# A change to a kernel

A Trainium2 kernel in raw Bass. Each change is traced through the code before it is run; then its result is given, and at the end why.

## The inputs

From the reference program:

~~~python
kernel_name = 'mk_adaln_d2_jaxref_r8_3db664'
~~~

The reference program's inputs, by name, type and shape:

~~~text
L0_attn_x: float32 [32, 256, 128]
L0_attn_Wq: float32 [128, 128]
L0_attn_Wk: float32 [32, 128]
L0_attn_Wv: float32 [32, 128]
L0_attn_Wo: float32 [128, 128]
L0_attn_E: float32 [255, 8]
L0_ffn_Wg: float32 [16, 128]
L0_ffn_W1: float32 [16, 128, 128]
L0_ffn_b1: float32 [16, 128]
L0_ffn_W2: float32 [16, 128, 128]
L0_ffn_b2: float32 [16, 128]
L0_ffn_W3: float32 [16, 128, 128]
L0_ffn_b3: float32 [16, 128]
L0_c: float32 [32, 128]
L0_wmod: float32 [128, 768]
L1_attn_W_in: float32 [512, 128]
L1_attn_conv_w: float32 [256, 1, 4]
L1_attn_conv_b: float32 [256]
L1_attn_W_x: float32 [40, 256]
L1_attn_W_dt: float32 [256, 8]
L1_attn_b_dt: float32 [256]
L1_attn_A_log: float32 [256, 16]
L1_attn_D_param: float32 [256]
L1_attn_W_out: float32 [128, 256]
L1_ffn_weight: float32 [128, 128]
L1_ffn_aux_weight1: float32 [128, 128]
L1_ffn_aux_weight2: float32 [128, 128]
L1_ffn_bias: float32 [128]
L1_c: float32 [32, 128]
L1_wmod: float32 [128, 768]
~~~

## The kernel

This version passes the check below. Parts that the changes do not touch are left out, as marked.

~~~python
from contextlib import ExitStack
import concourse.bass as bass
from concourse import mybir
F32 = mybir.dt.float32
BF16 = mybir.dt.bfloat16
I32 = mybir.dt.int32
ALU = mybir.AluOpType
ACT = mybir.ActivationFunctionType
AX_X = mybir.AxisListType.X
P = 128
B, T, D = 32, 256, 128
PAIRS = B // 2
TOK = 2 * T
TILES = TOK // P
# ... lines 15 to 25 left out
ALL_CHUNKS = CHUNKS * PAIRS
ALL_GROUPS = GROUPS * PAIRS
# ... lines 28 to 31 left out
NE, NG, TOPK, TOPG, ROUTE_SCALE = 16, 4, 4, 2, 2.5
WROWS = 32
WB = 3
BPARTS = 3
DI, NH, NS, DTR, KC = 256, 2, 16, 8, 4
DC = 16
SG = 2
BATCHES = 32
HB = 6
RING = 4
# ... lines 42 to 48 stand in the diff
    ("wo_x", (P, G * D)), ("e_shift", (QB * HD, NB * T)), ("wg_t", (P, NE)), ("w1_t", (P, NE * P)),
    ("w3_t", (P, NE * P)), ("w2_t", (P, NE * P)), ("b1_r", (1, NE * P)), ("b3_c", (P, NE)), ("b2_r", (WROWS, D)),
    ("one_of", (BPARTS, BPARTS)), ("c_t", (P, 2 * B)), ("wmod", (P, 2 * 6 * D)), ("win_t", (P, 2 * DI)),
    ("conv_w", (P, NH * KC)), ("conv_b", (P, NH)), ("wx_bc", (P, NH * 2 * NS)), ("wx_dt", (DTR, DI)),
    ("wdt_t", (DTR, DI)), ("b_dt", (P, NH)), ("a_log", (P, FETCHES * SG)), ("d_par", (P, NH)),
    ("wout_t", (P, NH * D)), ("ffn_w_t", (P, D)), ("ffn_a1", (P, D)), ("ffn_a2", (P, D)), ("ffn_b", (P, 1)),
    ("ident", (P, P)), ("mask_d", (P, G * QB)), ("sel_r", (P, P)), ("tie", (P, NG * NG)), ("sel_d", (P, 2 * 32)),
]
def build(nc, dram, out, q_rows, w_rows_d, dt_rows, bc_rows):
    ctx = ExitStack()
    with ctx:
# ... lines 60 to 63 left out
        bank = [ctx.enter_context(nc.psum_tensor(f"bank{k}", [P, 512], F32)) for k in range(8)]
# ... lines 65 to 84 left out
        ident = sb("ident", [P, P])
# ... lines 86 to 96 left out
        w_sb = ke[96:128, 1536:2048]
# ... lines 98 to 105 left out
        x_a = sb("x_a", [P, TILES, D])
# ... lines 107 to 125 left out
        w_bc = sb("w_bc", [P, WB, TOK])
        y_b = sb("y_b", [P, TOK])
        xn_s = y_b[:, :].rearrange("p (t d) -> p t d", t=TILES)
        x_b = sb("x_b", [P, 2, TILES, D])
# ... lines 130 to 159 left out
        we = sb("we", [P, TILES, WROWS])
        def ln_buffers(name, xn, s_done):
            return dict(st=sb("st_" + name, [P, TILES, 6]), mv=sb("mv_" + name, [P, TILES, 2]), sd=sb("sd_" + name, [P, TILES]),
                        rstd=sb("rstd_" + name, [P, TILES]), nw=sb("nw_" + name, [P, TILES]), xn=xn,
                        s_st=sem(name + "_st"), s_mv=sem(name + "_mv"), s_nw=sem(name + "_nw"), s_rstd=sem(name + "_rstd"),
                        s_xn=sem(name + "_xn"), s_tr=sem(name + "_tr"), s_h=s_done)
        a_h, b_h, n_h, f_h = sem("a_h"), sem("b_h"), sem("n_h"), sem("f_h")
        LN_A = ln_buffers("a", xn_a, a_h)
        LN_B = ln_buffers("b", xn_b, b_h)
        LN_S = ln_buffers("n", xn_s, n_h)
        LN_F = ln_buffers("f", xn_f, f_h)
# ... lines 171 to 177 left out
        ffn_w_t, ffn_a1, ffn_a2, ffn_m1 = (x_b[:, 0, k, :] for k in range(4))
# ... lines 179 to 184 left out
        loads = [("wq_t", flat(wq_t)), ("wk_t", flat(wk_t)), ("wv_t", flat(wv_t)), ("c_t", c_t), ("wmod", wmod),
                 ("conv_w", flat(conv_w)), ("conv_b", flat(conv_b)), ("wx_dt", wx_dt), ("wdt_t", wdt_t), ("b_dt", flat(b_dt)),
                 ("a_log", flat(neg_a)), ("d_par", flat(d_par)), ("ffn_w_t", ffn_w_t), ("ffn_a1", ffn_a1),
                 ("ffn_a2", ffn_a2), ("ffn_b", flat(ffn_b)), ("ident", flat(ident))]
# ... lines 189 to 195 left out
        with nc.Block() as block:
# ... lines 197 to 201 left out
            def _(pool):
                nc.gpsimd.memset(we[:, :, :], 0.0)
# ... lines 204 to 220 left out
            def _(act):
# ... lines 222 to 225 left out
                for k in range(NH):
                    nc.scalar.activation(w_dtx[:, k, :], bank[1 + k][:, 0:DI], ACT.Copy)
                act.wait_ge(s_m1, 1)
                nc.scalar.activation(ffn_m1, bank[3][:, 0:D], ACT.Copy).then_inc(s_m1c, 1)
                act.wait_ge(s_wc, 1)
                nc.scalar.activation(ffn_w[:, :], bank[4][:, 0:D], ACT.Copy)
            @block.vector
            def _(dve):
                nc.vector.memset(ones, 1.0)
                dve.wait_ge(loaded, LOADED)
                nc.vector.tensor_scalar(conv_b[:, :], conv_b[:, :], 0.5, None, ALU.mult)
                dve.wait_ge(s_nega, 1)
                nc.vector.tensor_scalar(neg_a[:, :], neg_a[:, :], -1.0, None, ALU.mult)
                dve.wait_ge(s_mod, 1)
                n = 0
                for m in range(12):
# ... lines 242 to 246 left out
                    else:
                        nc.vector.tensor_scalar(sgn, src, 0.0, 2.0, ALU.is_ge, ALU.mult).then_inc(s_modv, 1)
                        nc.vector.tensor_scalar(mod[:, m, :], src, -1.0, None, ALU.mult).then_inc(s_modv, 1)
# ... lines 250 to 255 left out
                        nc.vector.scalar_tensor_tensor(mod[:, m, :], sgn, -1.0, mod[:, m, :], ALU.add, ALU.mult).then_inc(s_modv, 1)
# ... lines 257 to 260 left out
        q_out = sem("q_out")
# ... lines 262 to 264 left out
        a_s, a_max, a_exp, a_t, a_tc, a_pv, a_ao, a_inv, a_dg, a_r, a_on = (
            sem("a_" + n) for n in ("s", "max", "exp", "t", "tc", "pv", "ao", "inv", "dg", "r", "on"))
        a_wo, a_y, a_back, a_res = (sem("a_" + n) for n in ("wo", "y", "back", "res"))
        m_logit, m_exp, m_ch, m_wt, m_cp, m_out = (sem("m_" + n) for n in ("logit", "exp", "ch", "wt", "cp", "out"))
        m_in = [sem(f"m_in{k}") for k in range(WB)]
        m_g, m_t, m_a, m_u, m_b, m_p, m_w2 = (sem("m_" + n) for n in ("g", "t", "a", "u", "b", "p", "w2"))
        b_y, b_back, b_x = sem("b_y"), sem("b_back"), sem("b_x")
# ... lines 272 to 279 left out
        f_o, f_y, f_bk, f_x3, f_m, f_t, f_g, f_x = (sem("f_" + n) for n in ("o", "y", "bk", "x3", "m", "t", "g", "x"))
        o_out = [sem(f"o_out{k}") for k in range(2)]
        loaded_e, b2_done = sem("loaded_e"), sem("b2_done")
        def scale_of(m, p, b):
            return mod[:, m, 2 * p + b:2 * p + b + 1]
        def half(ap, b):
            return ap[:, b * T:(b + 1) * T]
        def tile(ap, t):
            return ap[:, t * P:(t + 1) * P]
# ... lines 289 to 297 stand in the diff
        def chunk_due(lag, st):
            n, rest = divmod(st - lag, 4)
            return n if rest == 0 and 0 <= n < ALL_CHUNKS else None
        def group_due(lag, st):
            n, rest = divmod(st - lag, GROUP_STEPS)
# ... lines 303 to 309 stand in the diff
            return (p, BATCH_AT.index(rest)) if rest in BATCH_AT and 0 <= p < PAIRS else None
        def groups_valued(st):
            return max(0, min(ALL_GROUPS, (st - 1 - VALUES) // GROUP_STEPS + 1))
        def ln_stats_vector(dve, L, x, p):
            if p:
                dve.wait_ge(L["s_xn"], p)
            for t in range(TILES):
                last = nc.vector.bn_stats(L["st"][:, t, :], x[:, t, :])
            last.then_inc(L["s_st"], 1)
            dve.wait_ge(L["s_st"], p + 1)
# ... lines 320 to 327 stand in the diff
            nc.gpsimd.tensor_scalar(v, L["mv"][:, :, 1], EPS, None, ALU.add).then_inc(L["s_nw"], 1)
            pool.wait_ge(L["s_nw"], n + 1)
            nc.gpsimd.tensor_scalar(y.bitcast(I32), v.bitcast(I32), -0.5, float(ROOT_SEED), ALU.mult, ALU.add).then_inc(L["s_nw"], 1)
            n += 2
            for k in range(ROOT_STEPS):
                pool.wait_ge(L["s_nw"], n)
                nc.gpsimd.tensor_tensor(t, v, y, ALU.mult).then_inc(L["s_nw"], 1)
                pool.wait_ge(L["s_nw"], n + 1)
                nc.gpsimd.tensor_tensor(t, t, y, ALU.mult).then_inc(L["s_nw"], 1)
# ... lines 337 to 361 stand in the diff
            for t in range(TILES):
                last = nc.tensor.transpose(tile(dst, t), L["xn"][:, t, :], ident[:, :])
            last.then_inc(L["s_tr"], 1)
        def ln_out_scalar(act, L, p, shift, scale, src, h):
            act.wait_ge(L["s_tr"], p + 1)
            for b in range(2):
                last = nc.scalar.activation(half(h, b), half(src, b), ACT.Identity, bias=scale_of(shift, p, b),
# ... lines 369 to 373 left out
            last.then_inc(done, 1)
        def back_tensor(y, dst, done):
            for t in range(TILES):
                last = nc.tensor.transpose(tile(dst, t), tile(y, t), ident[:, :])
            last.then_inc(done, 1)
        def a_turned_tensor(pe, p, st):
            if groups_valued(st):
# ... lines 381 to 389 stand in the diff
            ln_out_scalar(act, LN_A, p, SA, CA, bank[3], h_a)
        def a_keys_tensor(pe, p):
            pe.wait_ge(a_h, p + 1)
            nc.tensor.matmul(bank[3][96:128, :], wk_t[:, :], h_a[:, :], start=True, stop=True).then_inc(a_k, 1)
        def a_keys_scalar(act, p):
            act.wait_ge(a_k, p + 1)
            if p >= 2:
                for q in range(PIECES):
                    act.wait_ge(ke_in[q], 32 * (p - 1))
            nc.scalar.activation(k_t[p % 2], bank[3][96:128, :], ACT.Copy).then_inc(a_kc, 1)
# ... lines 400 to 404 left out
        def a_values_in_scalar(act, p):
# ... lines 406 to 408 left out
            nc.scalar.activation(v_s[:, p % 2, :, :], bank[3][:, 0:TILES * KROWS].rearrange("p (t c) -> p t c", t=TILES),
                                 ACT.Copy).then_inc(a_vc, 1)
# ... lines 411 to 415 left out
        def a_query_scalar(act, p):
            act.wait_ge(a_q, p + 1)
            nc.scalar.activation(q_tok[:, :, :], tokens(bank[3]), ACT.Copy, scale=(1.0 / HD) ** 0.5).then_inc(a_qc, 1)
        def a_store_sync(sp, p):
# ... lines 420 to 424 left out
            sp.dma_start(q_rows.rearrange("(t q) c -> q t c", q=P), q_tok[:, :, :]).then_inc(q_out, 16)
        def a_scatter_sync(sp, p, b, k):
            sp.wait_ge(q_out, 16 * (p + 1))
# ... lines 428 to 477 left out
        def a_turn_tensor(pe, n):
# ... lines 479 to 481 left out
            for kh in range(2):
                for k in range(2):
                    last = nc.tensor.transpose(tile(bank[2], 2 * kh + k), probs[:, n % 2, k, kh * P:(kh + 1) * P], ident[:, :])
            last.then_inc(a_t, 1)
        def a_turn_scalar(act, n):
# ... lines 487 to 490 left out
            nc.scalar.activation(probs_t[:, :, i0:i0 + 2, :].rearrange("p k i c -> p k (i c)"),
                                 bank[2][:, :].rearrange("p (k c) -> p k c", k=2), ACT.Copy).then_inc(a_tc, 1)
        def a_values_tensor(pe, n):
            p, g = divmod(n, GROUPS)
            pe.wait_ge(a_tc, CPG * (n + 1))
            if n:
                pe.wait_ge(a_on, n)
            if g == 0:
# ... lines 499 to 511 stand in the diff
                    last = nc.tensor.matmul(
                        bank[3][32 * r:32 * r + 32, :].rearrange("p (i g a) -> p i g a", g=G, a=QB),
                        v_s[:, p % 2, 2 * (g // 2) + kh, :], pt[:, kh, :, :, :, r], start=(kh == 0), stop=(kh == 1))
            last.then_inc(a_pv, 1)
        def a_values_scalar(act, n):
            act.wait_ge(a_pv, n + 1)
            if n:
                act.wait_ge(a_on, n)
            nc.scalar.activation(ao_raw[:, :], bank[3][:, :], ACT.Copy).then_inc(a_ao, 1)
        def a_inverse_vector(dve, n):
# ... lines 522 to 527 left out
            nc.vector.tensor_tensor(dg[:, :, :], rinv[:, cols].unsqueeze(2).broadcast_to([P, BPG, G * QB]),
                                    mask_d[:, :].unsqueeze(1).broadcast_to([P, BPG, G * QB]), ALU.mult).then_inc(a_dg, 1)
# ... lines 530 to 534 left out
        def a_scale_vector(dve, n):
            dve.wait_ge(a_r, n + 1)
            if n >= 2 and n % 2 == 0:
                dve.wait_ge(a_wo, n // 2)
            cols = slice(BPG * (n % 2), BPG * (n % 2 + 1))
            nc.vector.tensor_tensor(ao[:, cols, :, :].rearrange("p i g a -> p (i g a)"), ao_raw[:, :], bank[3][:, :],
# ... lines 541 to 546 stand in the diff
            last.then_inc(a_wo, 1)
        def a_out_scalar(act, p, b):
            act.wait_ge(a_wo, 2 * p + b + 1)
            nc.scalar.activation(half(y_a, b), half(bank[3], b), ACT.Identity, bias=0.0, scale=scale_of(GA, p, b)).then_inc(a_y, 1)
        def a_back_tensor(pe, p):
            pe.wait_ge(a_y, 2 * p + 2)
            back_tensor(y_a, bank[3], a_back)
        def a_end_vector(dve, p):
            dve.wait_ge(a_back, p + 1)
            dve.wait_ge(xr_in, 16 * (p + 1))
            if p >= 2:
                dve.wait_ge(b_x, p - 1)
            nc.vector.tensor_tensor(x1[:, p % 2, :, :], x_res[:, :, :], tokens(bank[3]), ALU.add).then_inc(a_res, 1)
        def b_stats_vector(dve, p):
            dve.wait_ge(a_res, p + 1)
            ln_stats_vector(dve, LN_B, x1[:, p % 2, :, :], p)
        def b_turned_tensor(pe, p):
            pe.wait_ge(a_res, p + 1)
            ln_tensor(pe, LN_B, bank[3], p)
        def b_norm_scalar(act, p):
            act.wait_ge(a_back, p + 1)
            ln_norm_scalar(act, LN_B, x1[:, p % 2, :, :], p)
        def b_turned_scalar(act, p):
            if p >= 2:
                act.wait_ge(m_u, NE * (p - 1))
            ln_out_scalar(act, LN_B, p, SB, CB, bank[3], h_b[:, p % 2, :])
# ... lines 573 to 577 left out
        def m_logits_scalar(act, p):
            act.wait_ge(m_logit, p + 1)
            if p:
                act.wait_ge(m_ch, ROUTE_STEPS * p)
            nc.scalar.activation(gate[:, :, :].rearrange("p t e -> p (t e)"), bank[3][:, 0:TILES * NE], ACT.Exp,
                                 scale=-1.0).then_inc(m_exp, 1)
        def m_route_vector(dve, p, k):
# ... lines 585 to 588 left out
            if ROUTE_STEPS * p + k:
                dve.wait_ge(m_ch, ROUTE_STEPS * p + k)
# ... lines 591 to 606 left out
            elif k == 4:
                nc.vector.tensor_tensor(ties[:, :, :, :].rearrange(flat_g), ties[:, :, :, :].rearrange(flat_g),
                                        tie[:, :].unsqueeze(1).broadcast_to([P, TILES, NG * NG]), ALU.mult).then_inc(m_ch, 1)
# ... lines 610 to 615 left out
            elif k == 8:
                nc.vector.tensor_tensor(masked[:, :, :].rearrange(flat_e, g=NG), score[:, :, :].rearrange(flat_e, g=NG), open_,
                                        ALU.mult).then_inc(m_ch, 1)
# ... lines 619 to 634 left out
            elif k == 14:
                nc.vector.scalar_tensor_tensor(equal[:, :, :], prefix[:, :, :], TOPK + 0.5, equal[:, :, :], ALU.is_lt,
                                               ALU.mult).then_inc(m_ch, 1)
            elif k == 15:
                nc.vector.tensor_tensor(picked[:, :, :], picked[:, :, :], equal[:, :, :], ALU.add).then_inc(m_ch, 1)
            elif k == 16:
                nc.vector.tensor_tensor(picked[:, :, :], picked[:, :, :], score[:, :, :], ALU.mult).then_inc(m_ch, 1)
            elif k == 17:
                nc.vector.tensor_reduce(few[:, :], picked[:, :, :], AX_X, ALU.add).then_inc(m_ch, 1)
            elif k == 18:
                nc.vector.reciprocal(few[:, :], few[:, :]).then_inc(m_ch, 1)
            elif k == 19:
# ... lines 647 to 665 stand in the diff
                for k in range(WB):
                    sp.wait_ge(m_in[k], 16 * len(range(k, NE * p, WB)))
            sp.dma_start(w_rows_d, w_sb[0:NE, :]).then_inc(m_out, 16)
        def m_fetch_sync(sp, p, e):
            n = NE * p + e
            if e == 0:
                sp.wait_ge(m_out, 16 * (p + 1))
            if n >= WB:
                sp.wait_ge(m_p, n - WB + 1)
# ... lines 675 to 689 stand in the diff
            nc.tensor.matmul(bank[4][:, :], w1_t[:, e, :], h_b[:, p % 2, :], start=False, stop=True).then_inc(m_g, 1)
        def m_tanh_scalar(act, p, e):
            n = NE * p + e
            act.wait_ge(m_g, n + 1)
            if n >= 2:
                act.wait_ge(m_a, n - 1)
            nc.scalar.activation(th[:, n % 2, :], bank[4][:, :], ACT.Tanh, scale=0.5).then_inc(m_t, 1)
        def m_silu_vector(dve, p, e):
            n = NE * p + e
            dve.wait_ge(m_t, n + 1)
            if n >= 3:
                dve.wait_ge(m_w2, n - 2)
            nc.vector.scalar_tensor_tensor(zh[:, n % 3, :], th[:, n % 2, :], 1.0, bank[4][:, :], ALU.add, ALU.mult).then_inc(m_a, 1)
# ... lines 703 to 705 left out
        def m_up_vector(dve, p, e):
# ... lines 707 to 709 left out
            nc.vector.scalar_tensor_tensor(zh[:, n % 3, :], bank[4][:, :], b3_c[:, e:e + 1], zh[:, n % 3, :],
                                           ALU.add, ALU.mult).then_inc(m_b, 1)
        def m_weigh_gpsimd(pool, p, e):
            n = NE * p + e
            pool.wait_ge(m_b, n + 1)
            pool.wait_ge(m_in[n % WB], 16 * (n // WB + 1))
            nc.gpsimd.tensor_tensor(zh[:, n % 3, :], zh[:, n % 3, :], w_bc[:, n % WB, :], ALU.mult).then_inc(m_p, 1)
        def m_down_tensor(pe, p, e):
            n = NE * p + e
            pe.wait_ge(m_p, n + 1)
            nc.tensor.matmul(bank[5][:, :], w2_t[:, e, :], zh[:, n % 3, :], start=False, stop=(e == NE - 1)).then_inc(m_w2, 1)
        def m_end_scalar(act, p):
            act.wait_ge(m_w2, NE * (p + 1))
# ... lines 723 to 729 stand in the diff
            if p >= 2:
                dve.wait_ge(o_out[p % 2], 16 * (p // 2))
            nc.vector.tensor_tensor(x_b[:, p % 2, :, :], x1[:, p % 2, :, :], tokens(bank[4]), ALU.add).then_inc(b_x, 1)
        def s_stats_vector(dve, p):
            dve.wait_ge(b_x, p + 1)
            ln_stats_vector(dve, LN_S, x_b[:, p % 2, :, :], p)
        def s_norm_scalar(act, p):
            act.wait_ge(b_back, p + 1)
# ... lines 738 to 743 stand in the diff
                act.wait_ge(s_dbx, BATCHES * p)
                act.wait_ge(s_da, BATCHES * p)
            ln_out_scalar(act, LN_S, p, 6 + SA, 6 + CA, bank[4], h_s)
        def s_in_x_tensor(pe, p, h):
            pe.wait_ge(n_h, p + 1)
            if h:
# ... lines 750 to 759 left out
        def s_conv_vector(dve, p, h, back):
            a, x = (ap.rearrange("p (b t) -> p b t", b=2) for ap in (acc[:, h, :], bank[6][:, :]))
            if back == 0:
# ... lines 763 to 765 left out
                nc.vector.tensor_scalar(a, x, conv_w[:, h, KC - 1:KC], None, ALU.mult).then_inc(s_cv, 1)
            elif back < KC:
                dve.wait_ge(s_cv, KC * (2 * p + h) + back)
                nc.vector.scalar_tensor_tensor(a[:, :, back:], x[:, :, 0:T - back], conv_w[:, h, KC - 1 - back:KC - back],
                                               a[:, :, back:], ALU.mult, ALU.add).then_inc(s_cv, 1)
            else:
                dve.wait_ge(s_cv, KC * (2 * p + h + 1))
                nc.vector.tensor_scalar(act_z[:, h, :], acc[:, h, :], 0.5, conv_b[:, h:h + 1], ALU.mult, ALU.add).then_inc(s_cz, 1)
# ... lines 774 to 776 left out
        def s_silu_vector(dve, p, h):
# ... lines 778 to 781 left out
            nc.vector.scalar_tensor_tensor(x_conv[:, h, :], act_t[:, h, :], 1.0, act_z[:, h, :], ALU.add, ALU.mult).then_inc(s_xc, 1)
# ... lines 783 to 787 left out
        def s_zgate_vector(dve, p, h):
# ... lines 789 to 791 left out
            nc.vector.scalar_tensor_tensor(z_gate[:, h, :], gz_t[:, h, :], 1.0, bank[7][:, :], ALU.add, ALU.mult).then_inc(s_zg, 1)
# ... lines 793 to 811 left out
        def s_rows_scalar(act, p):
# ... lines 813 to 815 left out
            nc.scalar.activation(bc_sb, bank[6][96:128, :], ACT.Copy).then_inc(s_bcc, 1)
# ... lines 817 to 822 left out
        def s_soft_vector(dve, p, k):
# ... lines 824 to 828 left out
            elif k == 1:
                nc.vector.scalar_tensor_tensor(sp_u[:, :, :], sp_u[:, :, :], 1.0, sp_e[:, :, :], ALU.subtract,
                                               ALU.subtract).then_inc(s_spv, 1)
            elif k == 2:
                dve.wait_ge(s_spr, NH * (p + 1))
                nc.vector.tensor_tensor(sp_r[:, :, :], sp_r[:, :, :], sp_u[:, :, :], ALU.subtract).then_inc(s_spv, 1)
            else:
# ... lines 836 to 839 left out
                else:
                    dve.wait_ge(s_dt, 4 * p + 2 * h + 1)
                    nc.vector.tensor_tensor(dt_x[:, h, :], dt_s[:, h, :], x_conv[:, h, :], ALU.mult).then_inc(s_dt, 1)
# ... lines 843 to 858 left out
        def s_rows_in_sync(sp, p):
            sp.wait_ge(bc_out, 16 * (p + 1))
            for k in range(2 * SG):
                sp.dma_start(bc[:, k, :], bc_rows[8 * k:8 * k + 8, :].unsqueeze(1).broadcast_to([8, DC, TOK])).then_inc(bc_in, 16)
# ... lines 863 to 894 left out
        def s_input_gpsimd(pool, p, m):
# ... lines 896 to 903 left out
            nc.gpsimd.tensor_tensor(hb[at % HB], ring[n % RING][:, 1, :], bc[:, s, :], ALU.mult).then_inc(s_dbx, 1)
        def s_scan_vector(dve, p, m):
# ... lines 906 to 908 left out
            nc.vector.tensor_tensor_scan(hb[at % HB], bank[6][:, :], hb[at % HB], 0.0, ALU.mult, ALU.add).then_inc(s_h, 1)
        def s_read_gpsimd(pool, p, m):
            at = BATCHES * p + m
            pool.wait_ge(s_h, at + 1)
            nc.gpsimd.tensor_tensor(hb[at % HB], hb[at % HB], bc[:, SG + batch(m)[2], :], ALU.mult).then_inc(s_hc, 1)
# ... lines 914 to 925 left out
        def s_end_vector(dve, p, h):
            dve.wait_ge(s_y, BATCHES // 2 * p + BATCHES // 4 * (h + 1))
            nc.vector.scalar_tensor_tensor(z_gate[:, h, :], z_gate[:, h, :], 0.5, bank[7][:, :], ALU.mult, ALU.mult).then_inc(s_g, 1)
            dve.wait_ge(s_g, 2 * p + h + 1)
            nc.vector.scalar_tensor_tensor(z_gate[:, h, :], x_conv[:, h, :], d_par[:, h:h + 1], z_gate[:, h, :],
                                           ALU.mult, ALU.add).then_inc(s_yv, 1)
# ... lines 932 to 936 left out
        def f_out_scalar(act, p):
            act.wait_ge(f_o, p + 1)
            if p:
                act.wait_ge(f_bk, 2 * p)
            gate_scalar(bank[7], y_f, p, 6 + GA, f_y)
        def f_back_tensor(pe, p, st):
# ... lines 943 to 949 stand in the diff
            nc.vector.tensor_tensor(x_b[:, p % 2, :, :], x_b[:, p % 2, :, :], tokens(bank[3]), ALU.add).then_inc(f_x3, 1)
# ... lines 951 to 959 stand in the diff
                act.wait_ge(f_m, p)
            ln_out_scalar(act, LN_F, p, 6 + SB, 6 + CB, bank[3], h_f)
        def f_mix_tensor(pe, p):
            pe.wait_ge(f_h, p + 1)
            nc.tensor.matmul(bank[3][:, :], ffn_w[:, :], h_f[:, :], start=True, stop=True).then_inc(f_m, 1)
        def f_mix_scalar(act, p):
            act.wait_ge(f_m, p + 1)
            nc.scalar.activation(y_f[:, :], bank[3][:, :], ACT.Tanh, bias=ffn_b[:, :]).then_inc(f_t, 1)
            act.wait_ge(f_t, p + 1)
# ... lines 969 to 976 stand in the diff
            nc.vector.tensor_tensor(x_b[:, p % 2, :, :], x_b[:, p % 2, :, :], tokens(bank[3]), ALU.add).then_inc(f_x, 1)
        def f_store_sync(sp, p):
            sp.wait_ge(f_x, p + 1)
            sp.dma_start(out[p].rearrange("(t q) d -> q t d", q=P), x_b[:, p % 2, :, :]).then_inc(o_out[p % 2], 16)
        def step_sync(sp, st):
            p = due(-96, st)
            if p is not None:
                if p:
                    sp.wait_ge(a_xn, p)
                sp.dma_start(x_a[:, :, :], x_pair(p)).then_inc(xa_in, 16)
# ... lines 987 to 996 left out
            if p is not None:
                a_store_sync(sp, p)
            for b, k, at in ((0, 0, -22), (0, 1, 4), (1, 0, 37), (1, 1, 69)):
                p = due(at, st)
                if p is not None:
                    a_scatter_sync(sp, p, b, k)
# ... lines 1003 to 1026 stand in the diff
            at = batch_due(1, st)
            if at is not None and at[1] % 4 >= 2:
# ... lines 1029 to 1035 stand in the diff
            n = chunk_due(0, st)
            if n is not None:
# ... lines 1038 to 1051 stand in the diff
                a_turn_tensor(pe, n)
            n = group_due(VALUES, st)
            if n is not None:
                a_values_tensor(pe, n)
            n = group_due(41, st)
            if n is not None:
                a_inverse_tensor(pe, n)
# ... lines 1059 to 1063 left out
                a_turned_tensor(pe, p, st)
            p = due(-40, st)
            if p is not None:
                a_keys_tensor(pe, p)
            p = due(-36, st)
            if p is not None:
                a_values_in_tensor(pe, p)
# ... lines 1071 to 1128 stand in the diff
                s_decay_scalar(act, *at)
            at = expert_due(1, st)
            if at is not None:
                m_tanh_scalar(act, *at)
            n = chunk_due(8, st)
            if n is not None:
                a_turn_scalar(act, n)
            n = chunk_due(2, st)
            if n is not None:
                a_exp_scalar(act, n)
# ... lines 1139 to 1144 stand in the diff
            p = due(-38, st)
            if p is not None:
                a_keys_scalar(act, p)
            p = due(-34, st)
            if p is not None:
                a_values_in_scalar(act, p)
# ... lines 1151 to 1209 stand in the diff
            at = batch_due(1, st)
            if at is not None:
                s_scan_vector(dve, *at)
            n = chunk_due(1, st)
            if n is not None:
                a_max_vector(dve, n)
            at = expert_due(4, st)
            if at is not None:
                m_up_vector(dve, *at)
            at = expert_due(2, st)
# ... lines 1220 to 1223 left out
                a_inverse_vector(dve, n)
            n = group_due(43, st)
            if n is not None:
                a_scale_vector(dve, n)
            p = due(-76, st)
            if p is not None:
                dve.wait_ge(xa_in, 16 * (p + 1))
# ... lines 1231 to 1287 stand in the diff
            at = batch_due(3, st)
            if at is not None:
                s_read_gpsimd(pool, *at)
            at = expert_due(6, st)
            if at is not None:
                m_weigh_gpsimd(pool, *at)
            at = batch_due(-3, st)
            if at is not None:
                s_input_gpsimd(pool, *at)
# ... lines 1297 to 1320 stand in the diff
            dve.wait_ge(b1_step, 1)
            nc.vector.tensor_tensor(b1_f, b1_f, b1_p, ALU.subtract).then_inc(b1_step, 1)
            dve.wait_ge(b1_step, 2)
            nc.vector.tensor_copy(b1_m, b1_f).then_inc(b1_step, 1)
            dve.wait_ge(b1_step, 3)
            nc.vector.tensor_tensor(b1_f, b1_f, b1_m, ALU.subtract).then_inc(b1_step, 1)
            dve.wait_ge(b1_step, 4)
            nc.vector.tensor_copy(b1_l, b1_f).then_inc(b1_step, 1)
            dve.wait_ge(b1_step, 5)
            for k, part in enumerate((b1_p, b1_m, b1_l)):
                nc.vector.tensor_scalar(part, part, one_of[:, k:k + 1], None, ALU.mult).then_inc(b1_step, 1)
# ... lines 1332 to 1336 left out
        a_xn = LN_A["s_xn"]
        with nc.Block() as block:
            @block.sync
            def _(sp):
                for st in range(FIRST, LAST + 1):
# ... lines 1342 to 1349 left out
                sp.wait_ge(o_out[0], 16 * (PAIRS // 2))
                sp.wait_ge(o_out[1], 16 * (PAIRS // 2))
            @block.gpsimd
            def _(pool):
                for st in range(FIRST, LAST + 1):
                    step_gpsimd(pool, st)
            @block.tensor
            def _(pe):
                for st in range(FIRST, LAST + 1):
# ... lines 1359 to 1365 left out
            def _(act):
                for st in range(FIRST, LAST + 1):
                    step_scalar(act, st)
            @block.vector
            def _(dve):
                for st in range(FIRST, LAST + 1):
                    if st == 0:
                        dve.wait_ge(loaded_e, 16 * EARLY)
                    if st == 160:
                        dve.wait_ge(loaded_late, 16 * (len(late_loads) - EARLY))
                        nc.vector.tensor_scalar(b2_r, b2_r, 2.0, None, ALU.mult).then_inc(b2_done, 1)
                    step_vector(dve, st)
def kernel(**inputs):
# ... lines 1379 to 1395 left out
    b2 = np.zeros((WROWS, D), one)
# ... lines 1397 to 1405 left out
    arrays = {
# ... lines 1407 to 1417 left out
        "ffn_a2": f["L1_ffn_aux_weight2"], "ffn_b": f["L1_ffn_bias"][:, None], "ident": np.eye(P, dtype=one),
# ... lines 1419 to 1426 left out
    out = nc.dram_tensor("out", (PAIRS, TOK, D), F32, kind="ExternalOutput").ap()
# ... lines 1428 to 1434 left out
~~~

## The check

Each version is built for the chip and then run in the instruction-level simulator with its race detector on. The run must end, and the outputs must be finite and agree with the reference within bounds. A version can fail by a data race, a semaphore race, a deadlock, NaN or inf, wrong values, a read of memory that it has not written, or a refusal by the build. The simulator fills memory that was never written with NaN and refuses most reads of bytes that still belong to an earlier tile.

## Change 1, to the kernel above

~~~diff
--- before.py
+++ after.py
@@ -42,7 +42,7 @@
 FETCHES = DI // DC
 ROOT_SEED = 0x5F3759DF
 ROOT_STEPS = 3
-ROOT_MARKS = 1 + 4 * ROOT_STEPS
+ROOT_MARKS = 3 + 4 * ROOT_STEPS
 SA, CA, GA, SB, CB, GB = range(6)
 IN_SHAPES = [
     ("x", (PAIRS, TOK, D)), ("wq_t", (P, P)), ("wk_t", (P, KROWS)), ("wv_t", (P, KROWS)),
@@ -289,9 +289,10 @@
         def tokens(ap):
             return ap.rearrange("p (t d) -> p t d", t=TILES)
         STEPS = 4 * CHUNKS
-        EXPERT, SCAN, ROUTE_STEPS = 192, 352, 21
+        ROUTE_STEPS, ROUTE, EXPERT, EVERY = 21, 164, 192, 8
+        IN_X, SCAN, END, TURNED_S = 345, 384, 482, 3
         GROUP_STEPS, VALUES = 4 * CPG, 37
-        FIRST, LAST = -100, STEPS * (PAIRS - 1) + 510
+        FIRST, LAST = -100, STEPS * (PAIRS - 1) + 534
         def due(at, st):
             p, rest = divmod(st - at, STEPS)
             return p if rest == 0 and 0 <= p < PAIRS else None
@@ -303,7 +304,7 @@
             return n if rest == 0 and 0 <= n < ALL_GROUPS else None
         def expert_due(lag, st):
             p, rest = divmod(st - EXPERT - lag, STEPS)
-            return (p, rest // 6) if rest % 6 == 0 and rest // 6 < NE and 0 <= p < PAIRS else None
+            return (p, rest // EVERY) if rest % EVERY == 0 and 0 <= p < PAIRS else None
         BATCH_AT = [21 * m // 8 for m in range(BATCHES)]
         def batch_due(lag, st):
             p, rest = divmod(st - SCAN - lag, STEPS)
@@ -320,8 +321,8 @@
             for t in range(TILES):
                 last = nc.vector.bn_aggr(L["mv"][:, t, :], L["st"][:, t, :])
             last.then_inc(L["s_mv"], 1)
-        def ln_root_gpsimd(pool, L, p, offset=False):
-            v, y, t, n = L["sd"][:, :], L["rstd"][:, :], L["nw"][:, :], (ROOT_MARKS + 2 * offset) * p
+        def ln_root_gpsimd(pool, L, p):
+            v, y, t, n = L["sd"][:, :], L["rstd"][:, :], L["nw"][:, :], ROOT_MARKS * p
             pool.wait_ge(L["s_mv"], p + 1)
             if p:
                 pool.wait_ge(L["s_xn"], p)
@@ -337,25 +338,17 @@
                 pool.wait_ge(L["s_nw"], n + 2)
                 nc.gpsimd.tensor_scalar(t, t, -0.5, 1.5, ALU.mult, ALU.add).then_inc(L["s_nw"], 1)
                 pool.wait_ge(L["s_nw"], n + 3)
-                last = k == ROOT_STEPS - 1 and not offset
-                nc.gpsimd.tensor_tensor(y, y, t, ALU.mult).then_inc(L["s_rstd"] if last else L["s_nw"], 1)
+                nc.gpsimd.tensor_tensor(y, y, t, ALU.mult).then_inc(L["s_nw"], 1)
                 n += 4
-            if offset:
-                pool.wait_ge(L["s_nw"], n)
-                nc.gpsimd.tensor_tensor(t, y, L["mv"][:, :, 0], ALU.mult).then_inc(L["s_nw"], 1)
-                pool.wait_ge(L["s_nw"], n + 1)
-                nc.gpsimd.tensor_scalar(t, t, -1.0, None, ALU.mult).then_inc(L["s_rstd"], 1)
+            pool.wait_ge(L["s_nw"], n)
+            nc.gpsimd.tensor_tensor(t, y, L["mv"][:, :, 0], ALU.mult).then_inc(L["s_nw"], 1)
+            pool.wait_ge(L["s_nw"], n + 1)
+            nc.gpsimd.tensor_scalar(t, t, -1.0, None, ALU.mult).then_inc(L["s_rstd"], 1)
         def ln_norm_scalar(act, L, x, p):
             act.wait_ge(L["s_rstd"], p + 1)
             for t in range(TILES):
                 last = nc.scalar.activation(L["xn"][:, t, :], x[:, t, :], ACT.Identity, bias=L["nw"][:, t:t + 1],
                                             scale=L["rstd"][:, t:t + 1])
-            last.then_inc(L["s_xn"], 1)
-        def ln_norm_gpsimd(pool, L, x, p):
-            pool.wait_ge(L["s_rstd"], p + 1)
-            for t in range(TILES):
-                last = nc.gpsimd.tensor_scalar(L["xn"][:, t, :], x[:, t, :], L["mv"][:, t, 0:1], L["rstd"][:, t:t + 1],
-                                               ALU.subtract, ALU.mult)
             last.then_inc(L["s_xn"], 1)
         def ln_tensor(pe, L, dst, p):
             pe.wait_ge(L["s_xn"], p + 1)
@@ -381,9 +374,11 @@
                 pe.wait_ge(a_on, groups_valued(st))
             if p:
                 pe.wait_ge(a_y, 2 * p - 1)
-            if p >= 4:
-                pe.wait_ge(f_x3, p - 3)
             ln_tensor(pe, LN_A, bank[3], p)
+        def a_norm_scalar(act, p):
+            if p:
+                act.wait_ge(q_out, 16 * p)
+            ln_norm_scalar(act, LN_A, x_a, p)
         def a_turned_scalar(act, p):
             if p:
                 act.wait_ge(a_q, p)
@@ -499,13 +494,13 @@
                 pe.wait_ge(a_vc, p + 1)
                 if p:
                     pe.wait_ge(m_exp, p)
+            if g == 1 and p:
+                pe.wait_ge(m_cp, p)
             if g == 2:
                 pe.wait_ge(a_qc, min(p + 2, PAIRS))
                 pe.wait_ge(a_y, 2 * p + 1)
-                if p >= 3:
-                    pe.wait_ge(f_x3, p - 2)
             if g == 3 and p >= 3:
-                pe.wait_ge(f_x, p - 2)
+                pe.wait_ge(f_t, p - 2)
             pt = probs_t[:, :, :, :].rearrange("p k i (a g r) -> p k i g a r", g=G, r=H // G)
             for kh in range(2):
                 for r in range(H // G):
@@ -541,6 +536,8 @@
                                     ALU.mult).then_inc(a_on, 1)
         def a_out_tensor(pe, p, b):
             pe.wait_ge(a_on, GROUPS * p + 2 * (b + 1))
+            if b and p >= 2:
+                pe.wait_ge(f_x, p - 1)
             for g in range(G):
                 last = nc.tensor.matmul(half(bank[3], b).rearrange("p (i a) -> p i a", a=QB), wo_x[:, g, :], ao[:, :, g, :],
                                         start=(g == 0), stop=(g == G - 1))
@@ -647,19 +644,19 @@
                 nc.vector.tensor_scalar(few[:, :], few[:, :], 0.5 * ROUTE_SCALE, None, ALU.mult).then_inc(m_ch, 1)
             else:
                 nc.vector.tensor_tensor(we[:, :, 0:NE], picked[:, :, :], few_e, ALU.mult).then_inc(m_ch, 1)
-        def m_weights_tensor(pe, p):
+        def m_weights_tensor(pe, p, st):
             pe.wait_ge(m_ch, ROUTE_STEPS * (p + 1))
-            if p:
-                pe.wait_ge(b_y, p)
+            if groups_valued(st):
+                pe.wait_ge(a_on, groups_valued(st))
             for t in range(TILES):
-                last = nc.tensor.transpose(tile(bank[5], t)[0:WROWS, :], we[:, t, :], ident[:, :])
+                last = nc.tensor.transpose(tile(bank[3], t)[0:WROWS, :], we[:, t, :], ident[:, :])
             last.then_inc(m_wt, 1)
         def m_weights_scalar(act, p):
             act.wait_ge(m_wt, p + 1)
             if p:
-                act.wait_ge(m_w2, NE * p)
+                act.wait_ge(m_w2, NE * (p - 1) + 1)
                 act.wait_ge(m_out, 16 * p)
-            nc.scalar.activation(w_sb, bank[5][0:WROWS, :], ACT.Copy).then_inc(m_cp, 1)
+            nc.scalar.activation(w_sb, bank[3][0:WROWS, :], ACT.Copy).then_inc(m_cp, 1)
         def m_store_sync(sp, p):
             sp.wait_ge(m_cp, p + 1)
             if p:
@@ -675,15 +672,19 @@
             sp.dma_start(w_bc[:, n % WB, :], w_rows_d[e:e + 1, :].broadcast_to([P, TOK])).then_inc(m_in[n % WB], 16)
         def m_bias_tensor(pe, p):
             pe.wait_ge(m_cp, p + 1)
-            if p == 0:
+            if p:
+                pe.wait_ge(b_y, p)
+            else:
                 pe.wait_ge(b2_done, 1)
             nc.tensor.matmul(bank[5][:, :], b2_r, w_sb, start=True, stop=False)
         def m_gate_tensor(pe, p, e):
             n = NE * p + e
             if e == 0:
                 pe.wait_ge(b_h, p + 1)
-                if p:
-                    pe.wait_ge(n_h, p)
+            if e == 1 and p:
+                pe.wait_ge(b_x, p)
+            if e == TURNED_S and p:
+                pe.wait_ge(n_h, p)
             if n:
                 pe.wait_ge(m_b, n)
             nc.tensor.matmul(bank[4][:, :], b1_p[:, e * P:(e + 1) * P], ones, start=True, stop=False)
@@ -723,7 +724,7 @@
             gate_scalar(bank[5], y_b, p, GB, b_y)
         def m_back_tensor(pe, p):
             pe.wait_ge(b_y, p + 1)
-            pe.wait_ge(m_b, NE * (p + 1))
+            pe.wait_ge(m_b, min(NE * (p + 1) + 1, NE * PAIRS))
             back_tensor(y_b, bank[4], b_back)
         def m_end_vector(dve, p):
             dve.wait_ge(b_back, p + 1)
@@ -738,6 +739,7 @@
             ln_norm_scalar(act, LN_S, x_b[:, p % 2, :, :], p)
         def s_turned_tensor(pe, p):
             pe.wait_ge(b_x, p + 1)
+            pe.wait_ge(m_b, min(NE * (p + 1) + TURNED_S, NE * PAIRS))
             ln_tensor(pe, LN_S, bank[4], p)
         def s_turned_scalar(act, p):
             if p:
@@ -943,7 +945,6 @@
             pe.wait_ge(f_y, p + 1)
             if groups_valued(st):
                 pe.wait_ge(a_on, groups_valued(st))
-            pe.wait_ge(a_y, min(2 * (p + 3) + 1, 2 * PAIRS))
             back_tensor(y_f, bank[3], f_bk)
         def f_res_vector(dve, p):
             dve.wait_ge(f_bk, 2 * p + 1)
@@ -951,9 +952,11 @@
         def f_stats_vector(dve, p):
             dve.wait_ge(f_x3, p + 1)
             ln_stats_vector(dve, LN_F, x_b[:, p % 2, :, :], p)
-        def f_turned_tensor(pe, p, st):
-            if groups_valued(st):
-                pe.wait_ge(a_on, groups_valued(st))
+        def f_norm_scalar(act, p):
+            act.wait_ge(f_bk, 2 * p + 1)
+            ln_norm_scalar(act, LN_F, x_b[:, p % 2, :, :], p)
+        def f_turned_tensor(pe, p):
+            pe.wait_ge(f_x3, p + 1)
             ln_tensor(pe, LN_F, bank[3], p)
         def f_turned_scalar(act, p):
             if p:
@@ -969,8 +972,10 @@
             for b in range(2):
                 last = nc.scalar.activation(half(y_f, b), half(y_f, b), ACT.Identity, bias=0.0, scale=scale_of(6 + GB, p, b))
             last.then_inc(f_g, 1)
-        def f_end_tensor(pe, p):
+        def f_end_tensor(pe, p, st):
             pe.wait_ge(f_g, p + 1)
+            if groups_valued(st):
+                pe.wait_ge(a_on, groups_valued(st))
             back_tensor(y_f, bank[3], f_bk)
         def f_end_vector(dve, p):
             dve.wait_ge(f_bk, 2 * p + 2)
@@ -1003,24 +1008,20 @@
             p = due(181, st)
             if p is not None:
                 m_store_sync(sp, p)
-            p = due(184, st)
-            if p is not None:
-                for e in range(WB):
-                    m_fetch_sync(sp, p, e)
-            at = expert_due(8, st)
-            if at is not None and at[1] + WB < NE:
-                m_fetch_sync(sp, at[0], at[1] + WB)
-            p = due(332, st)
+            at = expert_due(-8, st)
+            if at is not None:
+                m_fetch_sync(sp, *at)
+            p = due(IN_X + 21, st)
             if p is not None:
                 s_rows_sync(sp, p)
+            p = due(IN_X + 23, st)
+            if p is not None:
+                s_rows_in_sync(sp, p)
             for h in range(NH):
-                p = due(336 + 2 * h, st)
+                p = due(IN_X + 25 + 2 * h, st)
                 if p is not None:
                     s_store_sync(sp, p, h)
-            p = due(339, st)
-            if p is not None:
-                s_rows_in_sync(sp, p)
-            p = due(340, st)
+            p = due(IN_X + 28, st)
             if p is not None:
                 for n in range(RING):
                     s_fetch_sync(sp, p, n)
@@ -1029,7 +1030,7 @@
                 n = batch(at[1])[0] + RING
                 if n < FETCHES:
                     s_fetch_sync(sp, at[0], n)
-            p = due(506, st)
+            p = due(END + 44, st)
             if p is not None:
                 f_store_sync(sp, p)
         def step_tensor(pe, st):
@@ -1038,14 +1039,14 @@
                 a_scores_tensor(pe, n)
             at = expert_due(0, st)
             if at is not None:
-                if at[1] == 0:
-                    m_bias_tensor(pe, at[0])
                 m_gate_tensor(pe, *at)
             at = expert_due(3, st)
             if at is not None:
                 m_up_tensor(pe, *at)
             at = expert_due(9, st)
             if at is not None:
+                if at[1] == 0:
+                    m_bias_tensor(pe, at[0])
                 m_down_tensor(pe, *at)
             n = chunk_due(7, st)
             if n is not None:
@@ -1071,58 +1072,58 @@
             p = due(-32, st)
             if p is not None:
                 a_query_tensor(pe, p)
-            for b, at in ((0, 76), (1, 140)):
+            p = due(524, st)
+            if p is not None:
+                f_end_tensor(pe, p, st)
+            for b, at in ((0, 76), (1, 142)):
                 p = due(at, st)
                 if p is not None:
                     a_out_tensor(pe, p, b)
-            p = due(144, st)
+            p = due(146, st)
             if p is not None:
                 a_back_tensor(pe, p)
-            p = due(156, st)
+            p = due(157, st)
             if p is not None:
                 b_turned_tensor(pe, p)
-            p = due(160, st)
+            p = due(161, st)
             if p is not None:
                 m_logits_tensor(pe, p)
             p = due(178, st)
             if p is not None:
-                m_weights_tensor(pe, p)
-            p = due(295, st)
+                m_weights_tensor(pe, p, st)
+            p = due(EXPERT + 16 * EVERY + 5, st)
             if p is not None:
                 m_back_tensor(pe, p)
-            p = due(307, st)
+            p = due(EXPERT + 18 * EVERY + 5, st)
             if p is not None:
                 s_turned_tensor(pe, p)
             for h in range(NH):
-                p = due(311 + 5 * h, st)
+                p = due(IN_X + 5 * h, st)
                 if p is not None:
                     s_in_x_tensor(pe, p, h)
             for h in range(NH):
-                p = due(324 + 2 * h, st)
+                p = due(IN_X + 13 + 2 * h, st)
                 if p is not None:
                     s_step_tensor(pe, p, h)
-            p = due(329, st)
+            p = due(IN_X + 18, st)
             if p is not None:
                 s_rows_tensor(pe, p)
             for h in range(NH):
-                p = due(331 + 5 * h, st)
+                p = due(IN_X + 20 + 5 * h, st)
                 if p is not None:
                     s_in_z_tensor(pe, p, h)
-            p = due(448, st)
+            p = due(END, st)
             if p is not None:
                 f_out_tensor(pe, p)
-            p = due(464, st)
+            p = due(492, st)
             if p is not None:
                 f_back_tensor(pe, p, st)
-            p = due(492, st)
-            if p is not None:
-                f_turned_tensor(pe, p, st)
-            p = due(496, st)
+            p = due(508, st)
+            if p is not None:
+                f_turned_tensor(pe, p)
+            p = due(511, st)
             if p is not None:
                 f_mix_tensor(pe, p)
-            p = due(501, st)
-            if p is not None:
-                f_end_tensor(pe, p)
         def step_scalar(act, st):
             at = batch_due(0, st)
             if at is not None:
@@ -1139,6 +1140,9 @@
             n = group_due(39, st)
             if n is not None:
                 a_values_scalar(act, n)
+            p = due(-68, st)
+            if p is not None:
+                a_norm_scalar(act, p)
             p = due(-42, st)
             if p is not None:
                 a_turned_scalar(act, p)
@@ -1151,59 +1155,62 @@
             p = due(-30, st)
             if p is not None:
                 a_query_scalar(act, p)
-            for b, at in ((0, 78), (1, 142)):
+            for b, at in ((0, 78), (1, 144)):
                 p = due(at, st)
                 if p is not None:
                     a_out_scalar(act, p, b)
-            p = due(153, st)
+            p = due(155, st)
             if p is not None:
                 b_norm_scalar(act, p)
-            p = due(157, st)
+            p = due(159, st)
             if p is not None:
                 b_turned_scalar(act, p)
-            p = due(162, st)
+            p = due(163, st)
             if p is not None:
                 m_logits_scalar(act, p)
-            p = due(179, st)
+            p = due(180, st)
             if p is not None:
                 m_weights_scalar(act, p)
-            p = due(293, st)
+            p = due(EXPERT + 16 * EVERY + 3, st)
             if p is not None:
                 m_end_scalar(act, p)
-            p = due(304, st)
+            p = due(EXPERT + 18 * EVERY + 1, st)
             if p is not None:
                 s_norm_scalar(act, p)
-            p = due(309, st)
+            p = due(EXPERT + 18 * EVERY + 6, st)
             if p is not None:
                 s_turned_scalar(act, p)
             for h in range(NH):
-                p = due(316 + 5 * h, st)
+                p = due(IN_X + 5 + 5 * h, st)
                 if p is not None:
                     s_conv_scalar(act, p, h)
             for h in range(NH):
-                p = due(326 + h, st)
+                p = due(IN_X + 15 + h, st)
                 if p is not None:
                     s_step_scalar(act, p, h)
-            p = due(328, st)
+            p = due(IN_X + 17, st)
             if p is not None:
                 s_exp_scalar(act, p)
-            p = due(330, st)
+            p = due(IN_X + 19, st)
             if p is not None:
                 s_log_scalar(act, p)
-            p = due(331, st)
+            p = due(IN_X + 20, st)
             if p is not None:
                 s_rows_scalar(act, p)
             for h in range(NH):
-                p = due(333 + 5 * h, st)
+                p = due(IN_X + 22 + 5 * h, st)
                 if p is not None:
                     s_z_scalar(act, p, h)
-            p = due(449, st)
+            p = due(END + 1, st)
             if p is not None:
                 f_out_scalar(act, p)
-            p = due(494, st)
+            p = due(509, st)
             if p is not None:
                 f_turned_scalar(act, p)
-            p = due(498, st)
+            p = due(502, st)
+            if p is not None:
+                f_norm_scalar(act, p)
+            p = due(512, st)
             if p is not None:
                 f_mix_scalar(act, p)
         def step_vector(dve, st):
@@ -1231,57 +1238,57 @@
                 ln_stats_vector(dve, LN_A, x_a, p)
                 if p == 0:
                     b1_parts_vector(dve)
-            p = due(146, st)
+            p = due(148, st)
             if p is not None:
                 a_end_vector(dve, p)
-            p = due(147, st)
+            p = due(149, st)
             if p is not None:
                 b_stats_vector(dve, p)
             for k in range(ROUTE_STEPS):
-                p = due(164 + k // 2, st)
+                p = due(ROUTE + k // 2, st)
                 if p is not None:
                     m_route_vector(dve, p, k)
-            p = due(297, st)
+            p = due(EXPERT + 16 * EVERY + 6, st)
             if p is not None:
                 m_end_vector(dve, p)
-            p = due(298, st)
+            p = due(EXPERT + 16 * EVERY + 7, st)
             if p is not None:
                 s_stats_vector(dve, p)
             for h in range(NH):
                 for k in range(KC + 1):
-                    p = due(312 + 5 * h + k, st)
+                    p = due(IN_X + 1 + 5 * h + k, st)
                     if p is not None:
                         s_conv_vector(dve, p, h, k)
             for h in range(NH):
-                p = due(318 + 5 * h, st)
+                p = due(IN_X + 7 + 5 * h, st)
                 if p is not None:
                     s_silu_vector(dve, p, h)
             for h in range(NH):
-                p = due(327 + h, st)
+                p = due(IN_X + 16 + h, st)
                 if p is not None:
                     s_relu_vector(dve, p, h)
             for k in range(7):
-                p = due(330 + k, st)
+                p = due(IN_X + 19 + k, st)
                 if p is not None:
                     s_soft_vector(dve, p, k)
-            p = due(333, st)
+            p = due(IN_X + 22, st)
             if p is not None:
                 s_zero_vector(dve, p)
             for h in range(NH):
-                p = due(335 + 5 * h, st)
+                p = due(IN_X + 24 + 5 * h, st)
                 if p is not None:
                     s_zgate_vector(dve, p, h)
-            for h, at in ((0, 403), (1, 446)):
+            for h, at in ((0, SCAN + 51), (1, SCAN + 94)):
                 p = due(at, st)
                 if p is not None:
                     s_end_vector(dve, p, h)
-            p = due(466, st)
+            p = due(494, st)
             if p is not None:
                 f_res_vector(dve, p)
-            p = due(467, st)
+            p = due(495, st)
             if p is not None:
                 f_stats_vector(dve, p)
-            p = due(503, st)
+            p = due(526, st)
             if p is not None:
                 f_end_vector(dve, p)
         def step_gpsimd(pool, st):
@@ -1297,24 +1304,15 @@
             p = due(-74, st)
             if p is not None:
                 ln_root_gpsimd(pool, LN_A, p)
-            p = due(-70, st)
-            if p is not None:
-                if p:
-                    pool.wait_ge(q_out, 16 * p)
-                ln_norm_gpsimd(pool, LN_A, x_a, p)
-            p = due(149, st)
-            if p is not None:
-                ln_root_gpsimd(pool, LN_B, p, offset=True)
-            p = due(300, st)
-            if p is not None:
-                ln_root_gpsimd(pool, LN_S, p, offset=True)
-            p = due(469, st)
+            p = due(151, st)
+            if p is not None:
+                ln_root_gpsimd(pool, LN_B, p)
+            p = due(EXPERT + 16 * EVERY + 9, st)
+            if p is not None:
+                ln_root_gpsimd(pool, LN_S, p)
+            p = due(497, st)
             if p is not None:
                 ln_root_gpsimd(pool, LN_F, p)
-            p = due(473, st)
-            if p is not None:
-                pool.wait_ge(f_bk, 2 * p + 1)
-                ln_norm_gpsimd(pool, LN_F, x_b[:, p % 2, :, :], p)
         def b1_parts_vector(dve):
             dve.wait_ge(b1_in, 32)
             nc.vector.tensor_copy(b1_p, b1_f).then_inc(b1_step, 1)
~~~

### Trace

1. The hunks, in order.
- `ROOT_MARKS` goes from 13 to 15: the `s_nw` count per pair.
- Constants: `EVERY` = 8, `IN_X`, `SCAN` 384, `END` 482, `LAST` +534.
- `expert_due` divides by `EVERY` and drops the `< NE` test.
- `ln_root_gpsimd` always makes the offset in `nw`; `ln_norm_gpsimd` is removed; new `a_norm_scalar` and `f_norm_scalar`.
- `a_turned_tensor` loses a `f_x3` wait.
- `a_values_tensor` gains `m_cp` at g == 1, loses `f_x3` at g == 2, and takes `f_t` for `f_x` at g == 3.
- `a_out_tensor` gains an `f_x` wait for b = 1.
- Routing weights move from bank 5 to bank 3, with changed `m_w2` and `b_y` waits.
- `m_gate_tensor`, `m_back_tensor`, `s_turned_tensor`: bank 4 is handed between pairs by `b_x`, `n_h`, `m_b`.
- `f_back_tensor` loses `a_y`; `f_turned_tensor` takes `f_x3`; `f_end_tensor` takes `a_on`.
- The step tables for all five queues are re-timed.

2. Period. `CHUNKS` is left out. `a_wo`, `a_on` and `GROUPS * p + 2 * (b + 1)` with b up to 1 give four groups per pair. `expert_due` now returns `rest // 8` with no bound, which fits `NE` = 16 exactly when `STEPS` = 128. The old values agree: old `f_end_tensor` of pair q-3 at 128q - 384 + 501 = 128q + 117 precedes the old g == 3 wait `f_x >= q - 2` at 128q + 133. So `STEPS` = 128 and `GROUP_STEPS` = 32.

3. Root and norm. Marks on `s_nw`: one for the offset by EPS, one for the seed, 4 × 3 for the steps, one for `y * mean`; the last multiply goes to `s_rstd`. That is 15 = `ROOT_MARKS`. Pair 1 starts at n = 15, which matches. `rstd` is complete before the `s_rstd` increment through the `s_nw` waits. `a_norm_scalar` takes `nw` and `rstd` as [P,1] operands after `s_rstd >= p + 1`; ScalarE may read them from SBUF. Closed.

4. Experts. Expert e of pair p is gated at 128p + 192 + 8e. Fetch n is at 184 + 8n and waits for `m_p >= n - 2`, that is the weighing of n-3 at 198 + 8(n-3) = 174 + 8n. Earlier, so no cycle. The store of pair 1 at 309 needs the fetches of pair 0, the last at 184 + 120 = 304. Closed.

5. Bank 4 hand-over. `m_back_tensor(0)` at 192 + 128 + 5 = 325 waits `m_b >= 17`: the up projection of pair 1's expert 0 is at 323 on the tensor queue and 324 on the vector queue. Gate e = 1 at 328 waits `b_x >= 1`, produced at 326. `s_turned_tensor(0)` at 341 waits `m_b >= 19`, that is expert 2 of pair 1, gated at 336, up at 339 and 340. Gate e = 3 at 344 waits `n_h >= 1`, produced at 342. All producers come before their waits.

6. Routing weights in bank 3. `m_weights_tensor(p)` at 178: `groups_valued` = (178 - 38) // 32 + 1 = 5, so `a_on >= 5`; the fifth scaling is at 43 + 128 = 171. The next bank 3 writer, g == 1 of pair p+1 at 128 + 69 = 197, waits `m_cp >= p + 1`, copied at 180. The `w_sb` overwrite waits `m_w2 >= 16(p - 1) + 1`, whose down matmul follows the bias matmul of p-1 on TensorE, where the Trainium skill (TensorE page) states that matmuls complete in program order. Bias of pair 1 at 128 + 201 = 329 waits `b_y >= 1`; `m_end_scalar(0)` is at 323, after the last down at 321. Closed.

7. Final stage on bank 3, pair p: `f_back` 128p + 492, `f_turned` +508, `f_mix` +511, tanh read +512, `f_end` +524. Between them falls g == 3 of pair q = p + 3, at 128q + 133 = 128p + 517. It waits `f_t >= q - 2 = p + 1`: the tanh of pair p, already earlier. `f_end` at 524 (pair 0): `groups_valued` = (524 - 38) // 32 + 1 = 16, so `a_on >= 16`, and the sixteenth scaling is at 43 + 480 = 523. Closed.

8. Who waits for `f_end`'s read of bank 3? The new lines are `if b and p >= 2:` and `pe.wait_ge(f_x, p - 1)` in `a_out_tensor`, at 128q + 142. The semaphore `f_x` rises only in `f_end_vector`, once per pair, so `f_x >= q - 1` demands that pair q-2 has finished. `f_end_tensor` of pair q-2 stands at 128(q - 2) + 524 = 128q + 268, later than 128q + 142. The pair that has just used bank 3 is q-3, at 128q + 140, and it gives only `f_x = q - 2`. Is the wait one pair too far?

9. First trip with the guard open, q = 2. At st = 256 + 142 = 398 the tensor queue waits for `f_x >= 1`. That needs `f_end_vector(0)` at st = 526, which first does `dve.wait_ge(f_bk, 2 * p + 2)`, so `f_bk >= 2`. The increments of `f_bk` are the `back_tensor(y_f, bank[3], f_bk)` calls on the tensor queue: `f_back_tensor(0)` at 492 and `f_end_tensor(0)` at 524. Both are issued after step 398 in `for st in range(FIRST, LAST + 1)`. A wait on an engine's queue holds its later instructions; TensorE's only reordering, by the Trainium skill's TensorE page, is pulling LDWEIGHTS ahead of matmuls. `f_x` therefore stays 0.

10. Could another increment meet it? The printed `f_x` increment is only the `tensor_tensor` before `f_store_sync`; `f_x3` is a different semaphore. Pairs 0 and 1 skip the wait through `p >= 2`, so the run reaches step 398 and halts there. The other engines then stall: `a_out_scalar(2, 1)` needs `a_wo >= 6`, which never comes.

11. Other faults earlier than step 398? `a_turned_tensor` still has `a_y >= 2p - 1`, `a_on` and `s_xn`. `f_turned_tensor` is not reached. Steps 3 to 6 found no unordered access before 398, though the left-out lines of the scan stage were not examined.

12. Weighing: the cycle in steps 8 and 9 is certain on every schedule, because the waiting instruction and its producer sit on one in-order queue in the wrong order. No race or wrong value was found ahead of it. The forecast is a hang: the tensor queue stops in `a_out_tensor(pe, 2, 1)` waiting for `f_x >= 1`.

Verdict before the run: it deadlocks (chance of passing: 3 in 100).

### Result

The version deadlocked.

~~~text
DeadlockException: Deadlock detected!
simulate(): machine quiescent with 25 timeline(s) still parked — deadlock:
  Core 0: PE waits for DVE, DVE waits for PE.
  Core 0: PE is stuck at I-10235 (Matmult, kernel.py:542): f_x (Sem236) is 0 and must be >= 1. DVE I-27303 (TensorTensor, kernel.py:982) would add 1, but comes 288 instructions after I-26839, where DVE is stuck; 15 more instructions would add to it.
  Core 0: DVE is stuck at I-26839 (TensorReduce, kernel.py:461): a_s (Sem163) is 100 and must be >= 101. PE I-10248 (Matmult, kernel.py:455) would add 1, but comes 11 instructio
~~~

## Trying a fix

Steps 8 to 10 found this fault. The message shows the Matmult of `a_out_tensor` with `f_x` at 0, needing 1; DVE, which would add 1, is stuck at `a_s` 100 of 101, which PE supplies only later. The bound must name pair p - 3, not p - 2.

~~~diff
--- before.py
+++ after.py
@@ -537,6 +537,6 @@
         def a_out_tensor(pe, p, b):
             pe.wait_ge(a_on, GROUPS * p + 2 * (b + 1))
-            if b and p >= 2:
-                pe.wait_ge(f_x, p - 1)
+            if b and p >= 3:
+                pe.wait_ge(f_x, p - 2)
             for g in range(G):
                 last = nc.tensor.matmul(half(bank[3], b).rearrange("p (i a) -> p i a", a=QB), wo_x[:, g, :], ao[:, :, g, :],
~~~

For pair 3 the wait becomes `f_x >= 1`. `f_end_tensor(0)` stands at 524, ahead of `a_out_tensor(3, 1)` at 526, and `f_end_vector(0)` at 526 needs nothing later from PE. The pattern repeats every 128 steps and still guards the vector read of bank 3 before the matmuls overwrite it. The remaining risk is a second fault past step 398 that the hang hid, in the shifted scan stage or in the last pairs, where no `a_out_tensor` follows. Chance of passing: 88 in 100.

The patched version passed the check.

The run confirms that the deadlock is gone and that nothing else was reported through the last pairs; it was not run on a chip. The patch cures the fault: `a_out_tensor` still waits for the vector read of bank 3 by the last pair to use it before overwriting. It gives up no part of the change and no printed overlap. The printed code shows no other place to mend.

## Why change 1 failed

The rule comes from the code: an in-order queue cannot pass a wait whose increment depends on that queue's own later instructions. Before the change, `pe.wait_ge(f_x, p - 2)` at g == 3 of `a_values_tensor` protected bank 3. Its increment is on the vector queue, and the `f_end_tensor` on which that increment depends stood earlier on the tensor queue.

A chip would hang too (not run): the Trainium skill's page on debugging hangs lists unsatisfiable semaphore waits as a cause.

The trace in hindsight. The verdict before the run was right, and by the real cause. Steps 8 and 9 hold and decided it; step 10 rightly excluded another source for the increment. Step 12 is loose where it puts the waiting instruction and its producer on one queue: `f_x` is raised on the vector queue by `f_end_vector`, and it is the `f_end_tensor` which that instruction waits for that stands later on the tensor queue.

Step 2 derived the period of 128, because `CHUNKS` is left out; the stop of the vector queue at the scores of chunk 100, due at step 400, fits it. Step 11 left the scan stage open, and the deadlock report could not settle what comes after it. The patched version settles that stage for the simulator only.

To carry over. When a cross-pair wait is added to a re-timed software pipeline, compute the step of the instruction that raises the semaphore to that exact count, following its own waits back. If they lead to a later instruction on the waiting queue, in the same step or a later one, the wait cannot be met; here the pair index was one too high.
